# A change to a kernel

A Trainium2 kernel in raw Bass. Each change is traced through the code before it is run; then its result is given, and at the end why.

## The reference

~~~python
import numpy as np
import jax
import jax.numpy as jnp
def _softmax(x, axis=-1):
    return jax.nn.softmax(x, axis=axis)
def _gelu(x):
    return jax.nn.gelu(x, approximate=True)
def _silu(x):
    return jax.nn.silu(x)
def _sigmoid(x):
    return jax.nn.sigmoid(x)
def _layernorm(x, axis=-1, eps=1e-5):
    m = jnp.mean(x, axis=axis, keepdims=True)
    v = jnp.var(x, axis=axis, keepdims=True)
    return (x - m) / jnp.sqrt(v + eps)
def _scatter_add(tgt, idx, src, axis=0):
    return tgt.at[idx].add(src)
def _segment_sum(src, seg, n):
    return jax.ops.segment_sum(src, seg, n)
kernel_name = 'mk_adj_resnorm_d1_adj_64_16c427'
def setup_inputs(seed: int = 0):
    np.random.seed(seed)
    _w = jnp.asarray
    def _rec_inputs():
        import jax
        import jax.numpy as jnp
        _gk = jax.random.key(seed)
        x = -9.806e-05 + 1 * jax.random.normal(jax.random.fold_in(_gk, 1), (8192, 64), jnp.float32)
        _a = jax.random.bernoulli(jax.random.fold_in(_gk, 2), 0.00195312, (8192, 8192))
        _a = jnp.logical_or(_a, jnp.swapaxes(_a, -1, -2))
        _a = jnp.logical_or(_a, jnp.eye(8192, dtype=bool))
        _af = _a.astype(jnp.float32)
        adj = _af
        return x, adj
    x, adj = _rec_inputs()
    def _L0_gnn_setup():
        import jax, jax.numpy as jnp
        import numpy as np
        N, D_IN, D_OUT = (8192, 64, 64)
        MAX_NEIGH = 100
        DECAY = 0.5
        key = jax.random.key(seed)
        k1, k2, k3, k4 = jax.random.split(key, 4)
        stdv = 1.0 / np.sqrt(D_OUT)
        inputs = {'input': jax.random.normal(k1, (N, D_IN), dtype=jnp.float32), 'adj': jax.random.randint(k2, (N, N), 0, 2).astype(jnp.float32), 'weight': jax.random.uniform(k3, (D_IN, D_OUT), minval=-stdv, maxval=stdv, dtype=jnp.float32), 'bias': jax.random.uniform(k4, (D_OUT,), minval=-stdv, maxval=stdv, dtype=jnp.float32)}
        return inputs
    _L0_gnn_all = _L0_gnn_setup()
    _L0_gnn_in = {k: v for k, v in _L0_gnn_all.items() if k in ('weight', 'bias', )}
    del _L0_gnn_all
    return {
        "x": x,
        "adj": adj,
        "L0_gnn_weight": _L0_gnn_in["weight"],
        "L0_gnn_bias": _L0_gnn_in["bias"],
    }
def reference(x, adj, L0_gnn_weight, L0_gnn_bias):
    import jax
    import jax.numpy as jnp
    def _L0_gnn_ref(input, adj, weight, bias):
        import jax, jax.numpy as jnp
        import numpy as np
        N, D_IN, D_OUT = (8192, 64, 64)
        MAX_NEIGH = 100
        DECAY = 0.5
        support = input @ weight
        mask = (adj != 0).astype(support.dtype)
        rank = jnp.cumsum(mask, axis=1)
        deg = rank[:, -1:]
        k = jnp.minimum(deg, float(MAX_NEIGH))
        pos = rank - (deg - k)
        w = mask * jnp.where(pos > 0, DECAY ** (k - pos), 0.0)
        out = w @ support + bias
        return out
    x = _layernorm(x + _L0_gnn_ref(x, adj, L0_gnn_weight, L0_gnn_bias), axis=-1)
    return x
_drawn_inputs = setup_inputs
def setup_inputs(seed=0):
    import zlib
    import numpy as np
    out = dict(_drawn_inputs(seed))
    spreads = {}
    factors = {}
    for name, (base, spread) in spreads.items():
        noise = np.random.default_rng([zlib.crc32(name.encode()), seed]).standard_normal(out[name].shape)
        drawn = base * np.exp(spread * noise) if base else spread * noise
        out[name] = jnp.asarray(drawn.astype(out[name].dtype))
    for name, factor in factors.items():
        out[name] = (out[name] * factor).astype(out[name].dtype)
    return out
~~~

## The kernel

This version passes the check below.

~~~python
def bass_decayed_graph_layernorm(nc, x, adj, weight, bias, out):
    from contextlib import ExitStack
    import concourse.bass as bass
    from concourse import mybir
    fp32, bf16, u16 = mybir.dt.float32, mybir.dt.bfloat16, mybir.dt.uint16
    ALU = mybir.AluOpType
    ACT = mybir.ActivationFunctionType
    P = 128
    N, D = x.shape
    BLOCKS = N // P
    CHAINS = 2
    RUN = 4 * P
    ROWS = CHAINS * RUN
    TILES = ROWS // P
    SLABS = N // ROWS
    GROUP = 4
    RING = 4
    PASS = GROUP * RING
    PASSES = BLOCKS // PASS
    GROUPS = SLABS * BLOCKS // GROUP
    PARTS = 3
    PER_BANK = 2
    BANKS = TILES // PER_BANK
    MAX_NEIGH = 100
    OWN = 128
    SCALE = 2.0 ** (127 - MAX_NEIGH)
    EPS = 1e-5
    NORM_STEPS = 22
    PREP = 8
    PREPS = BLOCKS // PREP
    with ExitStack() as ctx:
        def sb(name, shape, dt):
            return ctx.enter_context(nc.sbuf_tensor(name, shape, dt))
        def pb(name, shape, dt):
            return ctx.enter_context(nc.psum_tensor(name, shape, dt))
        def sem(name):
            return ctx.enter_context(nc.semaphore(name))
        adj_ring = [sb(f"adj_ring{r}", [P, TILES, GROUP * P], fp32) for r in range(RING)]
        x_rows = sb("x_rows", [P, BLOCKS, D], fp32)
        x_bias = sb("x_bias", [P, BLOCKS, D], fp32)
        w_sb = sb("w_sb", [D, D], fp32)
        bias_sb = sb("bias_sb", [P, D], fp32)
        ident_f = sb("ident_f", [P, P], fp32)
        ident_b = sb("ident_b", [P, P], bf16)
        after = sb("after", [P, P], bf16)
        rest = sb("rest", [P, P], bf16)
        zeros = sb("zeros", [P, RUN], bf16)
        x_turned = sb("x_turned", [D, 2, PREP * P], fp32)
        sup_f = sb("sup_f", [P, 2, PREP * D], fp32)
        left_f = sb("left_f", [P, 2, PREP * D], fp32)
        support = sb("support", [P, BLOCKS, PARTS, D], bf16)
        mask = [sb(f"mask{i}", [P, ROWS], bf16) for i in range(4)]
        wts = [[sb(f"wts{c}_{i}", [P, RUN], bf16) for i in range(2)] for c in range(CHAINS)]
        sums = sb("sums", [P, TILES, PARTS, D], fp32)
        weight_bias = sb("weight_bias", [P, 1], fp32)
        y = sb("y", [P, TILES, D], fp32)
        y2 = sb("y2", [P, TILES, D], fp32)
        halves = sb("halves", [P, TILES, D // 2], fp32)
        mean = sb("mean", [P, TILES], fp32)
        inv = sb("inv", [P, TILES], fp32)
        one_dth = sb("one_dth", [P, TILES], fp32)
        eps = sb("eps", [P, TILES], fp32)
        minus_half = sb("minus_half", [P, TILES], fp32)
        result = sb("result", [P, TILES, D], fp32)
        turned = [pb(f"turned{i}", [P, ROWS], bf16) for i in range(2)]
        count = [pb(f"count{c}", [P, RUN], fp32) for c in range(CHAINS)]
        acc = [pb(f"acc{b}", [P, RUN], fp32) for b in range(BANKS)]
        consts_made = sem("consts_made")
        const_steps = sem("const_steps")
        small_loaded = sem("small_loaded")
        x_loaded = sem("x_loaded")
        x_transposed = sem("x_transposed")
        x_copied = sem("x_copied")
        sup_summed = sem("sup_summed")
        sup_copied = sem("sup_copied")
        sup_steps = sem("sup_steps")
        sup_split = sem("sup_split")
        adj_loaded = [sem(f"adj_loaded{r}") for r in range(RING)]
        block_turned = sem("block_turned")
        mask_ready = sem("mask_ready")
        counted = [sem(f"counted{c}") for c in range(CHAINS)]
        wts_ready = [sem(f"wts_ready{c}") for c in range(CHAINS)]
        slab_summed = sem("slab_summed")
        sums_copied = sem("sums_copied")
        norm_steps = sem("norm_steps")
        stored = sem("stored")
        block = ctx.enter_context(nc.Block())
        @block.sync
        def _(sp):
            sp.dma_start(w_sb[:, :], weight).then_inc(small_loaded, 16)
            sp.dma_start(bias_sb[:, :], bias.rearrange("(a d) -> a d", a=1).broadcast_to([P, D]))\
              .then_inc(small_loaded, 16)
            sp.dma_start(x_rows[:, :, :], x.rearrange("(t p) d -> p t d", p=P)).then_inc(x_loaded, 16)
            adj_tiles = adj.rearrange("(s t p) c -> s p t c", p=P, t=TILES)
            def load(r, slab, first_col):
                return sp.dma_start(adj_ring[r][:, :, :],
                             adj_tiles[bass.ds(slab, 1), :, :, bass.ds(first_col, GROUP * P)]
                             .rearrange("s p t c -> (s p) t c")).then_inc(adj_loaded[r], 16)
            def load_pass(slab, q):
                turned_before = sp.snap((slab * PASSES + q) * PASS - PASS)
                last_col = sp.snap(N - q * (PASS * P))
                for r in range(RING):
                    last_turned = sp.to_reg(turned_before + (r + 1) * GROUP)
                    load(r, slab, last_col - (r + 1) * (GROUP * P)).wait_op(
                        block_turned, last_turned, "sem-ge")
            for r in range(RING):
                load(r, 0, N - (r + 1) * (GROUP * P))
            with sp.Fori(1, PASSES) as q:
                load_pass(0, q)
            with sp.Fori(1, SLABS) as slab:
                with sp.Fori(0, PASSES) as q:
                    load_pass(slab, q)
        @block.gpsimd
        def _(pool):
            pool.memset(ident_f[:, :], 0.0).then_inc(const_steps, 1)
            pool.memset(after[:, :], 0.0).then_inc(const_steps, 1)
            pool.memset(rest[:, :], -1.0).then_inc(const_steps, 1)
            pool.memset(zeros[:, :], 0.0).then_inc(const_steps, 1)
            pool.memset(minus_half[:, :], -0.5).then_inc(const_steps, 1)
            pool.memset(one_dth[:, :], 1.0 / D).then_inc(const_steps, 1)
            pool.memset(eps[:, :], EPS).then_inc(const_steps, 1)
            pool.wait_ge(const_steps, 7)
            pool.affine_select(out=ident_f[:, :], in_=ident_f[:, :], compare_op=ALU.not_equal, fill=1.0,
                               base=0, pattern=[[-1, P]], channel_multiplier=1).then_inc(const_steps, 1)
            pool.affine_select(out=after[:, :], in_=after[:, :], compare_op=ALU.is_ge, fill=-1.0,
                               base=0, pattern=[[1, P]], channel_multiplier=-1).then_inc(const_steps, 1)
            pool.affine_select(out=rest[:, :], in_=rest[:, :], compare_op=ALU.is_ge, fill=0.0,
                               base=0, pattern=[[1, P]], channel_multiplier=-1).then_inc(const_steps, 1)
            pool.wait_ge(const_steps, 10)
            pool.affine_select(out=after[:, :], in_=after[:, :], compare_op=ALU.not_equal,
                               fill=float(OWN), base=0, pattern=[[-1, P]], channel_multiplier=1)\
                .then_inc(const_steps, 1)
            pool.affine_select(out=rest[:, :], in_=rest[:, :], compare_op=ALU.not_equal,
                               fill=-1.0 - OWN, base=0, pattern=[[-1, P]], channel_multiplier=1)\
                .then_inc(const_steps, 1)
            pool.tensor_copy(ident_b[:, :], ident_f[:, :]).then_inc(const_steps, 1)
            pool.wait_ge(const_steps, 13)
            pool.memset(y[:, :, :], 0.0).then_inc(consts_made, 1)
            pool.wait_ge(small_loaded, 32)
            pool.wait_ge(x_loaded, 16)
            pool.tensor_tensor(x_bias[:, :, :], x_rows[:, :, :],
                               bias_sb[:, :].rearrange("p (a d) -> p a d", a=1).broadcast_to([P, BLOCKS, D]),
                               ALU.add).then_inc(norm_steps, 1)
            out_tiles = out.rearrange("(s t p) d -> s p t d", p=P, t=TILES)
            def spread(a):
                return a.rearrange("p (t a) -> p t a", a=1).broadcast_to([P, TILES, D])
            def add_halves(total, values, step):
                half = D // 2
                while half > 1:
                    step(pool.tensor_tensor(halves[:, :, 0:half], values[:, :, 0:half],
                                            values[:, :, half:2 * half], ALU.add))
                    values, half = halves, half // 2
                step(pool.tensor_tensor(total[:, :].rearrange("p (t a) -> p t a", a=1), values[:, :, 0:1],
                                        values[:, :, 1:2], ALU.add))
            def norm(slab):
                before = pool.snap(slab * NORM_STEPS + 1)
                steps = [0]
                def step(instruction):
                    instruction.then_inc(norm_steps, 1)
                    steps[0] += 1
                    pool.wait_ge(norm_steps, before + steps[0])
                pool.wait_ge(norm_steps, before)
                pool.wait_ge(sums_copied, (slab + 1) * BANKS)
                step(pool.tensor_tensor(y[:, :, :], sums[:, :, 2, :], sums[:, :, 1, :], ALU.add))
                step(pool.tensor_tensor(y[:, :, :], y[:, :, :], sums[:, :, 0, :], ALU.add))
                step(pool.tensor_tensor(y[:, :, :], y[:, :, :], x_bias[:, bass.ds(slab * TILES, TILES), :],
                                        ALU.add))
                add_halves(mean, y, step)
                step(pool.tensor_tensor(mean[:, :], mean[:, :], one_dth[:, :], ALU.mult))
                step(pool.tensor_tensor(y[:, :, :], y[:, :, :], spread(mean[:, :]), ALU.subtract))
                step(pool.tensor_tensor(y2[:, :, :], y[:, :, :], y[:, :, :], ALU.mult))
                add_halves(inv, y2, step)
                step(pool.tensor_tensor(inv[:, :], inv[:, :], one_dth[:, :], ALU.mult))
                step(pool.tensor_tensor(inv[:, :], inv[:, :], eps[:, :], ALU.add))
                step(pool.tensor_tensor(inv[:, :], inv[:, :], minus_half[:, :], ALU.pow))
                step(pool.tensor_tensor(result[:, :, :], y[:, :, :], spread(inv[:, :]), ALU.mult))
                assert steps[0] == NORM_STEPS
                pool.dma_start(out_tiles[bass.ds(slab, 1), :, :, :].rearrange("s p t d -> (s p) t d"),
                               result[:, :, :]).then_inc(stored, 16)
                pool.wait_ge(stored, (slab + 1) * 16)
            with pool.Fori(0, SLABS) as slab:
                norm(slab)
        @block.scalar
        def _(act):
            for s in range(PREPS):
                for h in range(2):
                    act.wait_ge(x_transposed, 2 * s + h + 1)
                    if h == 0 and s >= 2:
                        act.wait_ge(sup_summed, s - 1)
                    act.activation(x_turned[:, s % 2, h * RUN:(h + 1) * RUN], acc[h][0:D, :], ACT.Copy)\
                       .then_inc(x_copied, 1)
                act.wait_ge(sup_summed, s + 1)
                if s >= 2:
                    act.wait_ge(sup_split, s - 1)
                act.activation(sup_f[:, s % 2, :], acc[2 + s % 2][:, :], ACT.Copy, scale=SCALE)\
                   .then_inc(sup_copied, 1)
                act.activation(support[:, s * PREP:(s + 1) * PREP, 0, :],
                               acc[2 + s % 2][:, :].rearrange("p (t d) -> p t d", d=D), ACT.Copy, scale=SCALE)\
                   .then_inc(sup_copied, 1)
            def weigh(c, k, done):
                act.wait_ge(counted[c], done + (k + 1))
                act.activation(wts[c][k % 2][:, :].bitcast(u16), count[c][:, :], ACT.Relu,
                               scale=128.0, bias=weight_bias[:, 0:1]).then_inc(wts_ready[c], 1)
            with act.Fori(0, SLABS) as slab:
                with act.Fori(0, PASSES) as q:
                    done = act.snap((slab * PASSES + q) * PASS)
                    for k in range(PASS):
                        for c in range(CHAINS):
                            weigh(c, k, done)
                act.wait_ge(slab_summed, slab + 1)
                act.wait_ge(norm_steps, slab * NORM_STEPS + 1)
                for b in range(BANKS):
                    act.activation(sums[:, b * PER_BANK:(b + 1) * PER_BANK, :, :],
                                   acc[b][:, 0:PER_BANK * PARTS * D]
                                   .rearrange("p (t s d) -> p t s d", t=PER_BANK, s=PARTS),
                                   ACT.Copy).then_inc(sums_copied, 1)
        @block.vector
        def _(dve):
            dve.memset(weight_bias[:, :], 128.0 * (MAX_NEIGH - OWN)).then_inc(consts_made, 1)
            for s in range(PREPS):
                tiles = support[:, s * PREP:(s + 1) * PREP, :, :]
                f = sup_f[:, s % 2, :].rearrange("p (t d) -> p t d", d=D)
                left = left_f[:, s % 2, :].rearrange("p (t d) -> p t d", d=D)
                dve.wait_ge(sup_copied, 2 * s + 2)
                dve.tensor_tensor(left, f, tiles[:, :, 0, :], ALU.subtract).then_inc(sup_steps, 1)
                dve.wait_ge(sup_steps, 2 * s + 1)
                dve.tensor_copy(tiles[:, :, 1, :], left).then_inc(sup_steps, 1)
                dve.wait_ge(sup_steps, 2 * s + 2)
                dve.tensor_tensor(tiles[:, :, 2, :], left, tiles[:, :, 1, :], ALU.subtract)\
                   .then_inc(sup_split, 1)
            with dve.Fori(0, SLABS * PASSES) as step:
                done = dve.snap(step * PASS)
                for k in range(PASS):
                    dve.wait_ge(block_turned, done + (k + 1))
                    dve.tensor_scalar(mask[k % 4][:, :], turned[k % 2][:, :], 0.0, None, ALU.not_equal)\
                       .then_inc(mask_ready, 1)
        @block.tensor
        def _(pe):
            mm = nc.tensor.matmul
            pe.wait_ge(consts_made, 2)
            pe.wait_ge(small_loaded, 32)
            pe.wait_ge(x_loaded, 16)
            def turn_x(s):
                for h in range(2):
                    if s >= 1:
                        pe.wait_ge(x_copied, 2 * s - 1 + h)
                    for t in range(PREP // 2):
                        last = nc.tensor.transpose(acc[h][0:D, t * P:(t + 1) * P],
                                                   x_rows[:, s * PREP + h * (PREP // 2) + t, :],
                                                   ident_f[:, :])
                    last.then_inc(x_transposed, 1)
            turn_x(0)
            for s in range(PREPS):
                if s + 1 < PREPS:
                    turn_x(s + 1)
                pe.wait_ge(x_copied, 2 * s + 2)
                if s >= 2:
                    pe.wait_ge(sup_copied, 2 * s - 2)
                for t in range(PREP):
                    last = mm(acc[2 + s % 2][:, t * D:(t + 1) * D], x_turned[:, s % 2, t * P:(t + 1) * P],
                              w_sb[:, :], start=True, stop=True)
                last.then_inc(sup_summed, 1)
            def turn(k, loads, first):
                r, b = k // GROUP % RING, k % GROUP
                if first == 0 and b == 0:
                    pe.wait_ge(adj_loaded[r], loads)
                upper = adj_ring[r][:, :, :].bitcast(bf16)
                col = (GROUP - 1 - b) * 2 * P
                for t in range(first, first + TILES // 2):
                    last = nc.tensor.transpose(turned[k % 2][:, t * P:(t + 1) * P],
                                               upper[:, t, col + 1:col + 2 * P:2], ident_b[:, :])
                if first:
                    last.then_inc(block_turned, 1)
            def count_after(c, k, done):
                if c == 0:
                    pe.wait_ge(mask_ready, done + (k + 1))
                mm(count[c][:, :], after[:, :], mask[k % 4][:, c * RUN:(c + 1) * RUN], start=False,
                   stop=True, skip_group_check=True).then_inc(counted[c], 1)
            def count_rest_and_add_up(c, k, done, blk):
                pe.wait_ge(wts_ready[c], done + (k + 1))
                mm(count[c][:, :], rest[:, :], mask[k % 4][:, c * RUN:(c + 1) * RUN], start=False,
                   stop=True, skip_group_check=True)
                for t in range(RUN // P):
                    tile = c * (RUN // P) + t
                    at = tile % PER_BANK * PARTS * D
                    last = mm(acc[tile // PER_BANK][:, at:at + PARTS * D], wts[c][k % 2][:, t * P:(t + 1) * P],
                              support[:, bass.ds(blk, 1), :, :].rearrange("p b s d -> p (b s d)"),
                              start=False, stop=True, skip_group_check=True)
                return last
            def start_slab(slab):
                for c in range(CHAINS):
                    last = mm(count[c][:, :], zeros[:, 0:P], zeros[:, :], start=True, stop=True,
                              skip_group_check=True)
                if slab is not None:
                    last.then_inc(slab_summed, 1)
                    pe.wait_ge(sums_copied, slab * BANKS)
                else:
                    pe.wait_ge(sup_copied, 2 * PREPS)
                for b in range(BANKS):
                    mm(acc[b][:, :], zeros[:, 0:P], zeros[:, :], start=True, stop=True, skip_group_check=True)
            def one_pass(slab, q, final=False):
                n = pe.snap(slab * PASSES + q)
                done = pe.snap(n * PASS)
                loads = pe.snap((n + 1) * 16)
                first_blk = pe.snap((BLOCKS - 1) - q * PASS)
                def ahead(k, first):
                    if k < PASS:
                        turn(k, loads, first)
                    elif not final:
                        turn(k - PASS, loads + 16, first)
                count_after(0, 0, done)
                for k in range(PASS):
                    blk = pe.snap(first_blk - k)
                    ahead(k + 2, 0)
                    count_after(1, k, done)
                    count_rest_and_add_up(0, k, done, blk)
                    ahead(k + 2, TILES // 2)
                    if k + 1 < PASS:
                        count_after(0, k + 1, done)
                    last = count_rest_and_add_up(1, k, done, blk)
                return last
            for k in range(2):
                for first in (0, TILES // 2):
                    turn(k, 16, first)
            pe.wait_ge(sup_split, PREPS)
            start_slab(None)
            with pe.Fori(0, SLABS - 1) as slab:
                with pe.Fori(0, PASSES) as q:
                    one_pass(slab, q)
                start_slab(slab + 1)
            with pe.Fori(0, PASSES - 1) as q:
                one_pass(SLABS - 1, q)
            one_pass(SLABS - 1, PASSES - 1, final=True).then_inc(slab_summed, 1)
def kernel(**inputs):
    import concourse.bacc as bacc
    import numpy as np
    from concourse import mybir
    from concourse.bass_utils import run_bass_kernel_spmd
    nc = bacc.Bacc("TRN2", target_bir_lowering=False, num_devices=1)
    arrays, args = {}, []
    for name in ("x", "adj", "L0_gnn_weight", "L0_gnn_bias"):
        a = np.ascontiguousarray(inputs[name])
        arrays[f"in_{name}"] = a
        args.append(nc.dram_tensor(f"in_{name}", a.shape, mybir.dt.from_np(a.dtype), kind="ExternalInput").ap())
    args.append(nc.dram_tensor("out_0", inputs["x"].shape, mybir.dt.float32, kind="ExternalOutput").ap())
    bass_decayed_graph_layernorm(nc, *args)
    return run_bass_kernel_spmd(nc, [arrays], core_ids=[0]).results[0]["out_0"]
~~~

## The check

Each version is built for the chip and then run in the instruction-level simulator with its race detector on. The run must end, and the outputs must be finite and agree with the reference within bounds. A version can fail by a data race, a semaphore race, a deadlock, NaN or inf, wrong values, a read of memory that it has not written, or a refusal by the build. The simulator fills memory that was never written with NaN and refuses most reads of bytes that still belong to an earlier tile.

## Change 1, to the kernel above

~~~diff
--- before.py
+++ after.py
@@ -1,23 +1,23 @@
-def bass_decayed_graph_layernorm(nc, x, adj, weight, bias, out):
+def bass_decayed_graph_layernorm(nc, x, x_columns, adj_blocks, weight, bias, out):
     from contextlib import ExitStack
     import concourse.bass as bass
     from concourse import mybir
     fp32, bf16, u16 = mybir.dt.float32, mybir.dt.bfloat16, mybir.dt.uint16
     ALU = mybir.AluOpType
     ACT = mybir.ActivationFunctionType
+    AX = mybir.AxisListType
     P = 128
     N, D = x.shape
     BLOCKS = N // P
+    SLABS, GROUPS, _, GROUP, ROWS = adj_blocks.shape
     CHAINS = 2
-    RUN = 4 * P
-    ROWS = CHAINS * RUN
+    RUN = ROWS // CHAINS
     TILES = ROWS // P
-    SLABS = N // ROWS
-    GROUP = 4
+    RUN_TILES = RUN // P
     RING = 4
     PASS = GROUP * RING
     PASSES = BLOCKS // PASS
-    GROUPS = SLABS * BLOCKS // GROUP
+    MASKS = 8
     PARTS = 3
     PER_BANK = 2
     BANKS = TILES // PER_BANK
@@ -25,9 +25,9 @@
     OWN = 128
     SCALE = 2.0 ** (127 - MAX_NEIGH)
     EPS = 1e-5
-    NORM_STEPS = 22
-    PREP = 8
+    PREP = RUN // D
     PREPS = BLOCKS // PREP
+    NORM_STEPS = 10
     with ExitStack() as ctx:
         def sb(name, shape, dt):
             return ctx.enter_context(nc.sbuf_tensor(name, shape, dt))
@@ -35,76 +35,73 @@
             return ctx.enter_context(nc.psum_tensor(name, shape, dt))
         def sem(name):
             return ctx.enter_context(nc.semaphore(name))
-        adj_ring = [sb(f"adj_ring{r}", [P, TILES, GROUP * P], fp32) for r in range(RING)]
-        x_rows = sb("x_rows", [P, BLOCKS, D], fp32)
-        x_bias = sb("x_bias", [P, BLOCKS, D], fp32)
+        adj_ring = [sb(f"adj_ring{r}", [P, GROUP, ROWS], fp32) for r in range(RING)]
+        mask = [sb(f"mask{i}", [P, ROWS], bf16) for i in range(MASKS)]
+        wts = [[sb(f"wts{c}_{i}", [P, RUN], bf16) for i in range(2)] for c in range(CHAINS)]
+        x_cols = sb("x_cols", [D, N], fp32)
         w_sb = sb("w_sb", [D, D], fp32)
-        bias_sb = sb("bias_sb", [P, D], fp32)
-        ident_f = sb("ident_f", [P, P], fp32)
-        ident_b = sb("ident_b", [P, P], bf16)
+        sup_f = sb("sup_f", [P, 2, PREP * D], fp32)
+        left_f = sb("left_f", [P, 2, PREP * D], fp32)
+        support = sb("support", [P, BLOCKS, PARTS, D], bf16)
         after = sb("after", [P, P], bf16)
         rest = sb("rest", [P, P], bf16)
         zeros = sb("zeros", [P, RUN], bf16)
-        x_turned = sb("x_turned", [D, 2, PREP * P], fp32)
-        sup_f = sb("sup_f", [P, 2, PREP * D], fp32)
-        left_f = sb("left_f", [P, 2, PREP * D], fp32)
-        support = sb("support", [P, BLOCKS, PARTS, D], bf16)
-        mask = [sb(f"mask{i}", [P, ROWS], bf16) for i in range(4)]
-        wts = [[sb(f"wts{c}_{i}", [P, RUN], bf16) for i in range(2)] for c in range(CHAINS)]
+        ones = sb("ones", [P, RUN], bf16)
+        seed = sb("seed", [P, P], bf16)
+        x_bias = sb("x_bias", [P, BLOCKS, D], fp32)
+        bias_sb = sb("bias_sb", [P, D], fp32)
         sums = sb("sums", [P, TILES, PARTS, D], fp32)
-        weight_bias = sb("weight_bias", [P, 1], fp32)
         y = sb("y", [P, TILES, D], fp32)
         y2 = sb("y2", [P, TILES, D], fp32)
-        halves = sb("halves", [P, TILES, D // 2], fp32)
         mean = sb("mean", [P, TILES], fp32)
+        var = sb("var", [P, TILES], fp32)
         inv = sb("inv", [P, TILES], fp32)
-        one_dth = sb("one_dth", [P, TILES], fp32)
-        eps = sb("eps", [P, TILES], fp32)
         minus_half = sb("minus_half", [P, TILES], fp32)
         result = sb("result", [P, TILES, D], fp32)
-        turned = [pb(f"turned{i}", [P, ROWS], bf16) for i in range(2)]
         count = [pb(f"count{c}", [P, RUN], fp32) for c in range(CHAINS)]
         acc = [pb(f"acc{b}", [P, RUN], fp32) for b in range(BANKS)]
-        consts_made = sem("consts_made")
-        const_steps = sem("const_steps")
-        small_loaded = sem("small_loaded")
+        spare = [pb(f"spare{b}", [P, RUN], fp32) for b in range(2)]
+        prep_bank = spare + count + acc
+        ones_made = sem("ones_made")
+        tri_steps = sem("tri_steps")
+        tri_made = sem("tri_made")
+        w_loaded = sem("w_loaded")
+        cols_loaded = sem("cols_loaded")
+        bias_loaded = sem("bias_loaded")
         x_loaded = sem("x_loaded")
-        x_transposed = sem("x_transposed")
-        x_copied = sem("x_copied")
         sup_summed = sem("sup_summed")
         sup_copied = sem("sup_copied")
         sup_steps = sem("sup_steps")
         sup_split = sem("sup_split")
         adj_loaded = [sem(f"adj_loaded{r}") for r in range(RING)]
-        block_turned = sem("block_turned")
         mask_ready = sem("mask_ready")
+        mask_used = sem("mask_used")
         counted = [sem(f"counted{c}") for c in range(CHAINS)]
         wts_ready = [sem(f"wts_ready{c}") for c in range(CHAINS)]
         slab_summed = sem("slab_summed")
         sums_copied = sem("sums_copied")
         norm_steps = sem("norm_steps")
+        inverted = sem("inverted")
         stored = sem("stored")
         block = ctx.enter_context(nc.Block())
         @block.sync
         def _(sp):
-            sp.dma_start(w_sb[:, :], weight).then_inc(small_loaded, 16)
+            sp.dma_start(w_sb[:, :], weight).then_inc(w_loaded, 16)
+            sp.dma_start(x_cols[:, :], x_columns).then_inc(cols_loaded, 16)
+            def load(r, slab, group):
+                return sp.dma_start(adj_ring[r][:, :, :],
+                                    adj_blocks[bass.ds(slab, 1), bass.ds(group, 1), :, :, :]
+                                    .rearrange("s g p b r -> (s g p) b r")).then_inc(adj_loaded[r], 16)
+            def load_pass(slab, q):
+                before = sp.snap((slab * PASSES + q) * PASS - PASS)
+                for r in range(RING):
+                    compared = sp.to_reg(before + (r + 1) * GROUP)
+                    load(r, slab, q * RING + r).wait_op(mask_ready, compared, "sem-ge")
+            for r in range(RING):
+                load(r, 0, r)
             sp.dma_start(bias_sb[:, :], bias.rearrange("(a d) -> a d", a=1).broadcast_to([P, D]))\
-              .then_inc(small_loaded, 16)
-            sp.dma_start(x_rows[:, :, :], x.rearrange("(t p) d -> p t d", p=P)).then_inc(x_loaded, 16)
-            adj_tiles = adj.rearrange("(s t p) c -> s p t c", p=P, t=TILES)
-            def load(r, slab, first_col):
-                return sp.dma_start(adj_ring[r][:, :, :],
-                             adj_tiles[bass.ds(slab, 1), :, :, bass.ds(first_col, GROUP * P)]
-                             .rearrange("s p t c -> (s p) t c")).then_inc(adj_loaded[r], 16)
-            def load_pass(slab, q):
-                turned_before = sp.snap((slab * PASSES + q) * PASS - PASS)
-                last_col = sp.snap(N - q * (PASS * P))
-                for r in range(RING):
-                    last_turned = sp.to_reg(turned_before + (r + 1) * GROUP)
-                    load(r, slab, last_col - (r + 1) * (GROUP * P)).wait_op(
-                        block_turned, last_turned, "sem-ge")
-            for r in range(RING):
-                load(r, 0, N - (r + 1) * (GROUP * P))
+              .then_inc(bias_loaded, 16)
+            sp.dma_start(x_bias[:, :, :], x.rearrange("(t p) d -> p t d", p=P)).then_inc(x_loaded, 16)
             with sp.Fori(1, PASSES) as q:
                 load_pass(0, q)
             with sp.Fori(1, SLABS) as slab:
@@ -112,101 +109,59 @@
                     load_pass(slab, q)
         @block.gpsimd
         def _(pool):
-            pool.memset(ident_f[:, :], 0.0).then_inc(const_steps, 1)
-            pool.memset(after[:, :], 0.0).then_inc(const_steps, 1)
-            pool.memset(rest[:, :], -1.0).then_inc(const_steps, 1)
-            pool.memset(zeros[:, :], 0.0).then_inc(const_steps, 1)
-            pool.memset(minus_half[:, :], -0.5).then_inc(const_steps, 1)
-            pool.memset(one_dth[:, :], 1.0 / D).then_inc(const_steps, 1)
-            pool.memset(eps[:, :], EPS).then_inc(const_steps, 1)
-            pool.wait_ge(const_steps, 7)
-            pool.affine_select(out=ident_f[:, :], in_=ident_f[:, :], compare_op=ALU.not_equal, fill=1.0,
-                               base=0, pattern=[[-1, P]], channel_multiplier=1).then_inc(const_steps, 1)
+            pool.memset(zeros[:, :], 0.0).then_inc(ones_made, 1)
+            pool.memset(ones[:, :], 1.0).then_inc(ones_made, 1)
+            pool.memset(seed[:, :], (MAX_NEIGH - OWN) / P).then_inc(ones_made, 1)
+            pool.memset(after[:, :], 0.0).then_inc(tri_steps, 1)
+            pool.memset(rest[:, :], -1.0).then_inc(tri_steps, 1)
+            pool.wait_ge(tri_steps, 2)
             pool.affine_select(out=after[:, :], in_=after[:, :], compare_op=ALU.is_ge, fill=-1.0,
-                               base=0, pattern=[[1, P]], channel_multiplier=-1).then_inc(const_steps, 1)
+                               base=0, pattern=[[1, P]], channel_multiplier=-1).then_inc(tri_steps, 1)
             pool.affine_select(out=rest[:, :], in_=rest[:, :], compare_op=ALU.is_ge, fill=0.0,
-                               base=0, pattern=[[1, P]], channel_multiplier=-1).then_inc(const_steps, 1)
-            pool.wait_ge(const_steps, 10)
+                               base=0, pattern=[[1, P]], channel_multiplier=-1).then_inc(tri_steps, 1)
+            pool.wait_ge(tri_steps, 4)
             pool.affine_select(out=after[:, :], in_=after[:, :], compare_op=ALU.not_equal,
                                fill=float(OWN), base=0, pattern=[[-1, P]], channel_multiplier=1)\
-                .then_inc(const_steps, 1)
+                .then_inc(tri_made, 1)
             pool.affine_select(out=rest[:, :], in_=rest[:, :], compare_op=ALU.not_equal,
                                fill=-1.0 - OWN, base=0, pattern=[[-1, P]], channel_multiplier=1)\
-                .then_inc(const_steps, 1)
-            pool.tensor_copy(ident_b[:, :], ident_f[:, :]).then_inc(const_steps, 1)
-            pool.wait_ge(const_steps, 13)
-            pool.memset(y[:, :, :], 0.0).then_inc(consts_made, 1)
-            pool.wait_ge(small_loaded, 32)
+                .then_inc(tri_made, 1)
+            pool.memset(minus_half[:, :], -0.5).then_inc(tri_steps, 1)
+            pool.wait_ge(tri_steps, 5)
+            pool.wait_ge(bias_loaded, 16)
             pool.wait_ge(x_loaded, 16)
-            pool.tensor_tensor(x_bias[:, :, :], x_rows[:, :, :],
+            pool.tensor_tensor(x_bias[:, :, :], x_bias[:, :, :],
                                bias_sb[:, :].rearrange("p (a d) -> p a d", a=1).broadcast_to([P, BLOCKS, D]),
                                ALU.add).then_inc(norm_steps, 1)
             out_tiles = out.rearrange("(s t p) d -> s p t d", p=P, t=TILES)
-            def spread(a):
-                return a.rearrange("p (t a) -> p t a", a=1).broadcast_to([P, TILES, D])
-            def add_halves(total, values, step):
-                half = D // 2
-                while half > 1:
-                    step(pool.tensor_tensor(halves[:, :, 0:half], values[:, :, 0:half],
-                                            values[:, :, half:2 * half], ALU.add))
-                    values, half = halves, half // 2
-                step(pool.tensor_tensor(total[:, :].rearrange("p (t a) -> p t a", a=1), values[:, :, 0:1],
-                                        values[:, :, 1:2], ALU.add))
-            def norm(slab):
+            with pool.Fori(0, SLABS) as slab:
                 before = pool.snap(slab * NORM_STEPS + 1)
-                steps = [0]
-                def step(instruction):
-                    instruction.then_inc(norm_steps, 1)
-                    steps[0] += 1
-                    pool.wait_ge(norm_steps, before + steps[0])
-                pool.wait_ge(norm_steps, before)
-                pool.wait_ge(sums_copied, (slab + 1) * BANKS)
-                step(pool.tensor_tensor(y[:, :, :], sums[:, :, 2, :], sums[:, :, 1, :], ALU.add))
-                step(pool.tensor_tensor(y[:, :, :], y[:, :, :], sums[:, :, 0, :], ALU.add))
-                step(pool.tensor_tensor(y[:, :, :], y[:, :, :], x_bias[:, bass.ds(slab * TILES, TILES), :],
-                                        ALU.add))
-                add_halves(mean, y, step)
-                step(pool.tensor_tensor(mean[:, :], mean[:, :], one_dth[:, :], ALU.mult))
-                step(pool.tensor_tensor(y[:, :, :], y[:, :, :], spread(mean[:, :]), ALU.subtract))
-                step(pool.tensor_tensor(y2[:, :, :], y[:, :, :], y[:, :, :], ALU.mult))
-                add_halves(inv, y2, step)
-                step(pool.tensor_tensor(inv[:, :], inv[:, :], one_dth[:, :], ALU.mult))
-                step(pool.tensor_tensor(inv[:, :], inv[:, :], eps[:, :], ALU.add))
-                step(pool.tensor_tensor(inv[:, :], inv[:, :], minus_half[:, :], ALU.pow))
-                step(pool.tensor_tensor(result[:, :, :], y[:, :, :], spread(inv[:, :]), ALU.mult))
-                assert steps[0] == NORM_STEPS
+                pool.wait_ge(norm_steps, before + (NORM_STEPS - 1))
+                pool.tensor_tensor(inv[:, :], var[:, :], minus_half[:, :], ALU.pow).then_inc(inverted, 1)
+                pool.wait_ge(norm_steps, before + NORM_STEPS)
                 pool.dma_start(out_tiles[bass.ds(slab, 1), :, :, :].rearrange("s p t d -> (s p) t d"),
                                result[:, :, :]).then_inc(stored, 16)
-                pool.wait_ge(stored, (slab + 1) * 16)
-            with pool.Fori(0, SLABS) as slab:
-                norm(slab)
+            pool.wait_ge(stored, 16 * SLABS)
         @block.scalar
         def _(act):
             for s in range(PREPS):
-                for h in range(2):
-                    act.wait_ge(x_transposed, 2 * s + h + 1)
-                    if h == 0 and s >= 2:
-                        act.wait_ge(sup_summed, s - 1)
-                    act.activation(x_turned[:, s % 2, h * RUN:(h + 1) * RUN], acc[h][0:D, :], ACT.Copy)\
-                       .then_inc(x_copied, 1)
                 act.wait_ge(sup_summed, s + 1)
                 if s >= 2:
                     act.wait_ge(sup_split, s - 1)
-                act.activation(sup_f[:, s % 2, :], acc[2 + s % 2][:, :], ACT.Copy, scale=SCALE)\
+                act.activation(sup_f[:, s % 2, :], prep_bank[s][:, :], ACT.Copy, scale=SCALE)\
                    .then_inc(sup_copied, 1)
-                act.activation(support[:, s * PREP:(s + 1) * PREP, 0, :],
-                               acc[2 + s % 2][:, :].rearrange("p (t d) -> p t d", d=D), ACT.Copy, scale=SCALE)\
+                first = BLOCKS - (s + 1) * PREP
+                act.activation(support[:, first:first + PREP, 0, :],
+                               prep_bank[s][:, :].rearrange("p (t d) -> p t d", d=D), ACT.Copy, scale=SCALE)\
                    .then_inc(sup_copied, 1)
-            def weigh(c, k, done):
-                act.wait_ge(counted[c], done + (k + 1))
-                act.activation(wts[c][k % 2][:, :].bitcast(u16), count[c][:, :], ACT.Relu,
-                               scale=128.0, bias=weight_bias[:, 0:1]).then_inc(wts_ready[c], 1)
             with act.Fori(0, SLABS) as slab:
                 with act.Fori(0, PASSES) as q:
                     done = act.snap((slab * PASSES + q) * PASS)
                     for k in range(PASS):
                         for c in range(CHAINS):
-                            weigh(c, k, done)
+                            act.wait_ge(counted[c], done + (k + 1))
+                            act.activation(wts[c][k % 2][:, :].bitcast(u16), count[c][:, :], ACT.Relu,
+                                           scale=128.0).then_inc(wts_ready[c], 1)
                 act.wait_ge(slab_summed, slab + 1)
                 act.wait_ge(norm_steps, slab * NORM_STEPS + 1)
                 for b in range(BANKS):
@@ -216,9 +171,9 @@
                                    ACT.Copy).then_inc(sums_copied, 1)
         @block.vector
         def _(dve):
-            dve.memset(weight_bias[:, :], 128.0 * (MAX_NEIGH - OWN)).then_inc(consts_made, 1)
-            for s in range(PREPS):
-                tiles = support[:, s * PREP:(s + 1) * PREP, :, :]
+            def split(s):
+                first = BLOCKS - (s + 1) * PREP
+                tiles = support[:, first:first + PREP, :, :]
                 f = sup_f[:, s % 2, :].rearrange("p (t d) -> p t d", d=D)
                 left = left_f[:, s % 2, :].rearrange("p (t d) -> p t d", d=D)
                 dve.wait_ge(sup_copied, 2 * s + 2)
@@ -228,120 +183,154 @@
                 dve.wait_ge(sup_steps, 2 * s + 2)
                 dve.tensor_tensor(tiles[:, :, 2, :], left, tiles[:, :, 1, :], ALU.subtract)\
                    .then_inc(sup_split, 1)
-            with dve.Fori(0, SLABS * PASSES) as step:
-                done = dve.snap(step * PASS)
+            def compare(k):
+                dve.tensor_scalar(mask[k % MASKS][:, :], adj_ring[k // GROUP][:, k % GROUP, :], 0.0, None,
+                                  ALU.not_equal).then_inc(mask_ready, 1)
+            def compare_pass(slab, q):
+                n = dve.snap(slab * PASSES + q)
+                used_before = dve.snap(n * PASS - MASKS)
                 for k in range(PASS):
-                    dve.wait_ge(block_turned, done + (k + 1))
-                    dve.tensor_scalar(mask[k % 4][:, :], turned[k % 2][:, :], 0.0, None, ALU.not_equal)\
-                       .then_inc(mask_ready, 1)
+                    if k % GROUP == 0:
+                        dve.wait_ge(adj_loaded[k // GROUP], (n + 1) * 16)
+                    dve.wait_ge(mask_used, used_before + (k + 1))
+                    compare(k)
+            def norm(slab):
+                before = dve.snap(slab * NORM_STEPS + 1)
+                steps = [0]
+                def step(instruction):
+                    instruction.then_inc(norm_steps, 1)
+                    steps[0] += 1
+                    if steps[0] < NORM_STEPS:
+                        dve.wait_ge(norm_steps, before + steps[0])
+                def spread(a):
+                    return a[:, :].rearrange("p (t a) -> p t a", a=1).broadcast_to([P, TILES, D])
+                tt = dve.tensor_tensor
+                dve.wait_ge(norm_steps, before)
+                dve.wait_ge(sums_copied, (slab + 1) * BANKS)
+                step(tt(y[:, :, :], sums[:, :, 2, :], sums[:, :, 1, :], ALU.add))
+                step(tt(y[:, :, :], y[:, :, :], sums[:, :, 0, :], ALU.add))
+                step(tt(y[:, :, :], y[:, :, :], x_bias[:, bass.ds(slab * TILES, TILES), :], ALU.add))
+                step(dve.tensor_reduce(mean[:, :], y[:, :, :], AX.X, ALU.add))
+                step(dve.tensor_scalar(mean[:, :], mean[:, :], 1.0 / D, None, ALU.mult))
+                step(tt(y[:, :, :], y[:, :, :], spread(mean), ALU.subtract))
+                step(tt(y2[:, :, :], y[:, :, :], y[:, :, :], ALU.mult))
+                step(dve.tensor_reduce(var[:, :], y2[:, :, :], AX.X, ALU.add))
+                step(dve.tensor_scalar(var[:, :], var[:, :], 1.0 / D, EPS, ALU.mult, ALU.add))
+                dve.wait_ge(inverted, slab + 1)
+                if not isinstance(slab, int) or slab > 0:
+                    dve.wait_ge(stored, slab * 16)
+                step(tt(result[:, :, :], y[:, :, :], spread(inv), ALU.mult))
+                assert steps[0] == NORM_STEPS
+            for k in range(PASS):
+                if k % GROUP == 0:
+                    dve.wait_ge(adj_loaded[k // GROUP], 16)
+                if k >= MASKS:
+                    dve.wait_ge(mask_used, k - MASKS + 1)
+                compare(k)
+                if k < PREPS:
+                    split(k)
+            with dve.Fori(1, PASSES) as q:
+                compare_pass(0, q)
+            compare_pass(1, 0)
+            norm(0)
+            with dve.Fori(1, PASSES) as q:
+                compare_pass(1, q)
+            with dve.Fori(2, SLABS) as slab:
+                compare_pass(slab, 0)
+                norm(slab - 1)
+                with dve.Fori(1, PASSES) as q:
+                    compare_pass(slab, q)
+            norm(SLABS - 1)
         @block.tensor
         def _(pe):
             mm = nc.tensor.matmul
-            pe.wait_ge(consts_made, 2)
-            pe.wait_ge(small_loaded, 32)
-            pe.wait_ge(x_loaded, 16)
-            def turn_x(s):
-                for h in range(2):
-                    if s >= 1:
-                        pe.wait_ge(x_copied, 2 * s - 1 + h)
-                    for t in range(PREP // 2):
-                        last = nc.tensor.transpose(acc[h][0:D, t * P:(t + 1) * P],
-                                                   x_rows[:, s * PREP + h * (PREP // 2) + t, :],
-                                                   ident_f[:, :])
-                    last.then_inc(x_transposed, 1)
-            turn_x(0)
+            pe.wait_ge(w_loaded, 16)
+            pe.wait_ge(cols_loaded, 16)
             for s in range(PREPS):
-                if s + 1 < PREPS:
-                    turn_x(s + 1)
-                pe.wait_ge(x_copied, 2 * s + 2)
-                if s >= 2:
-                    pe.wait_ge(sup_copied, 2 * s - 2)
                 for t in range(PREP):
-                    last = mm(acc[2 + s % 2][:, t * D:(t + 1) * D], x_turned[:, s % 2, t * P:(t + 1) * P],
+                    tile = BLOCKS - (s + 1) * PREP + t
+                    last = mm(prep_bank[s][:, t * D:(t + 1) * D], x_cols[:, tile * P:(tile + 1) * P],
                               w_sb[:, :], start=True, stop=True)
                 last.then_inc(sup_summed, 1)
-            def turn(k, loads, first):
-                r, b = k // GROUP % RING, k % GROUP
-                if first == 0 and b == 0:
-                    pe.wait_ge(adj_loaded[r], loads)
-                upper = adj_ring[r][:, :, :].bitcast(bf16)
-                col = (GROUP - 1 - b) * 2 * P
-                for t in range(first, first + TILES // 2):
-                    last = nc.tensor.transpose(turned[k % 2][:, t * P:(t + 1) * P],
-                                               upper[:, t, col + 1:col + 2 * P:2], ident_b[:, :])
-                if first:
-                    last.then_inc(block_turned, 1)
-            def count_after(c, k, done):
-                if c == 0:
-                    pe.wait_ge(mask_ready, done + (k + 1))
-                mm(count[c][:, :], after[:, :], mask[k % 4][:, c * RUN:(c + 1) * RUN], start=False,
-                   stop=True, skip_group_check=True).then_inc(counted[c], 1)
-            def count_rest_and_add_up(c, k, done, blk):
-                pe.wait_ge(wts_ready[c], done + (k + 1))
-                mm(count[c][:, :], rest[:, :], mask[k % 4][:, c * RUN:(c + 1) * RUN], start=False,
-                   stop=True, skip_group_check=True)
-                for t in range(RUN // P):
-                    tile = c * (RUN // P) + t
-                    at = tile % PER_BANK * PARTS * D
-                    last = mm(acc[tile // PER_BANK][:, at:at + PARTS * D], wts[c][k % 2][:, t * P:(t + 1) * P],
-                              support[:, bass.ds(blk, 1), :, :].rearrange("p b s d -> p (b s d)"),
-                              start=False, stop=True, skip_group_check=True)
-                return last
+            pe.wait_ge(ones_made, 3)
+            pe.wait_ge(tri_made, 2)
             def start_slab(slab):
+                if isinstance(slab, int):
+                    pe.wait_ge(sup_copied, 2 * PREPS)
                 for c in range(CHAINS):
-                    last = mm(count[c][:, :], zeros[:, 0:P], zeros[:, :], start=True, stop=True,
+                    last = mm(count[c][:, :], seed[:, :], ones[:, :], start=True, stop=True,
                               skip_group_check=True)
-                if slab is not None:
+                if not isinstance(slab, int):
                     last.then_inc(slab_summed, 1)
                     pe.wait_ge(sums_copied, slab * BANKS)
-                else:
-                    pe.wait_ge(sup_copied, 2 * PREPS)
                 for b in range(BANKS):
                     mm(acc[b][:, :], zeros[:, 0:P], zeros[:, :], start=True, stop=True, skip_group_check=True)
-            def one_pass(slab, q, final=False):
-                n = pe.snap(slab * PASSES + q)
-                done = pe.snap(n * PASS)
-                loads = pe.snap((n + 1) * 16)
+            def one_pass(slab, q, first=False):
+                done = pe.snap((slab * PASSES + q) * PASS)
                 first_blk = pe.snap((BLOCKS - 1) - q * PASS)
-                def ahead(k, first):
-                    if k < PASS:
-                        turn(k, loads, first)
-                    elif not final:
-                        turn(k - PASS, loads + 16, first)
-                count_after(0, 0, done)
+                def count_after(c, k):
+                    if c == 0:
+                        pe.wait_ge(mask_ready, done + (k + 1))
+                    mm(count[c][:, :], after[:, :], mask[k % MASKS][:, c * RUN:(c + 1) * RUN],
+                       start=False, stop=True, skip_group_check=True).then_inc(counted[c], 1)
+                def count_rest_and_add_up(c, k, blk):
+                    pe.wait_ge(wts_ready[c], done + (k + 1))
+                    last = mm(count[c][:, :], rest[:, :], mask[k % MASKS][:, c * RUN:(c + 1) * RUN],
+                              start=False, stop=True, skip_group_check=True)
+                    if c == CHAINS - 1:
+                        last.then_inc(mask_used, 1)
+                    if first and c == 0 and k % PREP == 0:
+                        pe.wait_ge(sup_split, k // PREP + 1)
+                    for t in range(RUN_TILES):
+                        tile = c * RUN_TILES + t
+                        at = tile % PER_BANK * PARTS * D
+                        last = mm(acc[tile // PER_BANK][:, at:at + PARTS * D],
+                                  wts[c][k % 2][:, t * P:(t + 1) * P],
+                                  support[:, bass.ds(blk, 1), :, :].rearrange("p b s d -> p (b s d)"),
+                                  start=False, stop=True, skip_group_check=True)
+                    return last
+                count_after(0, 0)
                 for k in range(PASS):
                     blk = pe.snap(first_blk - k)
-                    ahead(k + 2, 0)
-                    count_after(1, k, done)
-                    count_rest_and_add_up(0, k, done, blk)
-                    ahead(k + 2, TILES // 2)
+                    count_after(1, k)
+                    count_rest_and_add_up(0, k, blk)
                     if k + 1 < PASS:
-                        count_after(0, k + 1, done)
-                    last = count_rest_and_add_up(1, k, done, blk)
+                        count_after(0, k + 1)
+                    last = count_rest_and_add_up(1, k, blk)
                 return last
-            for k in range(2):
-                for first in (0, TILES // 2):
-                    turn(k, 16, first)
+            start_slab(0)
+            one_pass(0, 0, first=True)
             pe.wait_ge(sup_split, PREPS)
-            start_slab(None)
-            with pe.Fori(0, SLABS - 1) as slab:
+            with pe.Fori(1, PASSES) as q:
+                one_pass(0, q)
+            with pe.Fori(1, SLABS) as slab:
+                start_slab(slab)
                 with pe.Fori(0, PASSES) as q:
                     one_pass(slab, q)
-                start_slab(slab + 1)
-            with pe.Fori(0, PASSES - 1) as q:
-                one_pass(SLABS - 1, q)
-            one_pass(SLABS - 1, PASSES - 1, final=True).then_inc(slab_summed, 1)
+            mm(spare[0][:, 0:P], zeros[:, 0:P], zeros[:, 0:P], start=True, stop=True)\
+                .then_inc(slab_summed, 1)
 def kernel(**inputs):
     import concourse.bacc as bacc
     import numpy as np
     from concourse import mybir
     from concourse.bass_utils import run_bass_kernel_spmd
+    P, GROUP, ROWS = 128, 4, 1024
+    x, adj = np.asarray(inputs["x"]), np.asarray(inputs["adj"])
+    n = x.shape[0]
+    adj_blocks = adj.T.reshape(n // (P * GROUP), GROUP, P, n // ROWS, ROWS)[::-1, ::-1].transpose(3, 0, 2, 1, 4)
+    laid_out = {
+        "x": x,
+        "x_columns": x.T,
+        "adj_blocks": adj_blocks,
+        "weight": np.asarray(inputs["L0_gnn_weight"]),
+        "bias": np.asarray(inputs["L0_gnn_bias"]),
+    }
     nc = bacc.Bacc("TRN2", target_bir_lowering=False, num_devices=1)
     arrays, args = {}, []
-    for name in ("x", "adj", "L0_gnn_weight", "L0_gnn_bias"):
-        a = np.ascontiguousarray(inputs[name])
+    for name, a in laid_out.items():
+        a = np.ascontiguousarray(a)
         arrays[f"in_{name}"] = a
         args.append(nc.dram_tensor(f"in_{name}", a.shape, mybir.dt.from_np(a.dtype), kind="ExternalInput").ap())
-    args.append(nc.dram_tensor("out_0", inputs["x"].shape, mybir.dt.float32, kind="ExternalOutput").ap())
+    args.append(nc.dram_tensor("out_0", x.shape, mybir.dt.float32, kind="ExternalOutput").ap())
     bass_decayed_graph_layernorm(nc, *args)
     return run_bass_kernel_spmd(nc, [arrays], core_ids=[0]).results[0]["out_0"]
~~~

### Trace

1. Hunks in order.
 - Arguments: `x_columns` and `adj_blocks` arrive, shapes come from `adj_blocks.shape`, `MASKS = 8`, `PREP = RUN // D`, `NORM_STEPS = 10`.
 - Buffers: the ring becomes [P, GROUP, ROWS]. `x_cols`, `ones`, `seed`, `var` arrive. `turned`, identities, `x_rows`, `x_turned`, `weight_bias`, `halves`, `one_dth`, `eps` go. `spare` and `prep_bank` arrive.
 - Semaphores: `mask_used`, `inverted`, `tri_*`, `ones_made` and split load semaphores arrive; `block_turned` goes.
 - Sync: loads wait on `mask_ready`.
 - Pool: constants, in-place `x_bias`, only the pow and the store.
 - Scalar: prep from `prep_bank[s]`, Relu without bias.
 - Vector: compares from SBUF, interleaved `split`, the norm.
 - Tensor: no transposes, seeded counts, new slab start, final spare matmul.
 - Host: transposed and reversed layout.

2. Shapes. The host array is (8, 16, 128, 4, 1024), so SLABS=8, GROUP=4, ROWS=1024, RUN=512, TILES=8, PREP=8, PREPS=8, PASS=16, PASSES=4, BANKS=4. PSUM holds 2 count + 4 acc + 2 spare = 8 banks of 2 KiB, exactly the chip's eight. SBUF per partition: ring 65536, masks 16384, x_cols 32768, support 24576, x_bias 16384, the rest about 28 KB: near 184 KB, well below about 208 KiB.

3. Does the layout keep the column order? `adj.T.reshape(16,4,128,8,1024)[::-1, ::-1]` puts columns 8064..8191 at group 0, b=0, with p ascending. The kernel pairs k=0 with `first_blk` = 63, and k=5 (group 1, b=1) with 58. Group 1 reversed is original group 14, b=1 reversed is 2, giving block 14*4+2 = 58. Rows stay slab*1024 + t*128 + p, as `out_tiles` expects.

4. Does the seed replace the bias? `(MAX_NEIGH - OWN) / P` = -28/128 = -0.21875, exact in bf16. Over 128 partitions times 1.0 it gives -28. A set entry has count -28 + 128 - later = 100 - later. Relu with scale 128 gives bf16 bits for 2^(100-later-127), and SCALE 2^27 restores 2^-later. An absent entry is negative and becomes 0. `after` + `rest` is -1 everywhere (128-129 on the diagonal), so the running count is right. At later=100 the value is 0, matching the cutoff.

5. Constants. `tri_steps` reaches 2 before the first selects, 4 before the second, 5 for `minus_half`. `ones_made` is awaited at 3 and `tri_made` at 2 by the PE before `start_slab(0)`. The removed `weight_bias` had one reader, also removed. `x_bias` is filled by DMA, awaited at 16, then added in place. `y` loses its memset, but its first norm step writes all of it.

6. Prep. s=0 writes `prep_bank[0]`, blocks 56..63; s=7 writes acc[3], blocks 0..7. Each s owns a bank, so no reuse wait is needed between s. Each column range gets a single `start=True` matmul; clearing the bank's bits leaves data alone, as the Trainium skill's PSUM page states. `sup_f[s % 2]` at s=2 waits `sup_split` 1, after split 0 read it. `left_f` follows through `sup_copied`. Count and acc banks are reused in `start_slab(0)` after `sup_copied` 16, all prep reads done.

7. Is support read early? In the first pass, k=0 waits `sup_split` 1 (blocks 63..56), k=8 waits 2 (55..48), and `PREPS` is awaited before q=1. Closed.

8. Could prep deadlock? Vector does compare(0..7) without `mask_used`, with split(k) after each. Scalar s waits `sup_summed` s+1 and, from s=2 on, split s-2. `start_slab(0)` needs only the 16 copies. At k=8 vector waits `mask_used` 1, which the PE gives after block 0. It proceeds.

9. Mask ring. Global block K waits K-7 uses: K=8 waits 1; K=64 (n=4, k=0) waits 57; K=511 waits 504. `mask_used` is on the chain-1 rest matmul, the last reader of that mask; earlier readers are earlier matmuls, and the TensorE page says matmuls complete in program order. Closed.

10. Adjacency ring. The load of pass n, slot r waits `mask_ready` (n-1)*16+4(r+1): n=1, r=0 waits 4; n=31, r=3 waits 496. That covers the four compares of the slot. Vector waits `adj_loaded[r]` (n+1)*16. One load is in flight per semaphore, so partial DMA increments cannot mix. Group indices run 0..15.

11. Weights and counts. ACT writes `wts[0][k % 2]` after `counted[0]` k+1, whose matmul follows add-up (0,k-1), hence also k-2's reads. Chain 1 is the same. The rest matmul waits `wts_ready`, so ACT has left the count bank before the PE writes it. With bias omitted, Relu takes the builder's default, nothing undefined in the printed buffers; this default is an unseen line.

12. Slab turnover. `start_slab(1)` seeds counts after `wts_ready` 64 for both chains, increments `slab_summed` to 1, waits `sums_copied` 4, then clears acc. Slab 7 waits 28. The last increment, on the `spare[0]` matmul, makes 8 and completes after all acc matmuls. Its bank's prep readers ended at `sup_copied` 16.

13. Can the delayed norm block? `compare_pass(1, 0)` needs up to 72 uses, so PE must enter slab 1, needing 4 copies; ACT needs `norm_steps` 1, from pool's add. For slab 2, ACT needs 11 before copying slab 1; norm(0) ran after `compare_pass(1, 0)`. At the end ACT needs 71, and norm(6) ran after `compare_pass(7, 0)`. No cycle.

14. Norm count: three adds, reduce, scale, subtract, square, reduce, scale+eps, multiply: 10. Pool's pow waits before+9, when `var` is written; vector waits `inverted` slab+1. Next `inv` write follows the previous result step. Each dependent step has its wait. The result multiply for slab s waits `stored` 16s; norm(0) has nothing to wait for, norm(7) waits 112. Pool issues the store after before+10. `norm_steps` has two incrementers, but vector waits for pool's 1 first.

15. Operands. Reduce [P,8,64] along X into [P,8] fp32 is a free-axis reduction; vector inputs all start at partition 0; pool never touches PSUM. `snap` on plain integers already occurred in the old final pass. The argument order of `tensor_reduce` is not printed, a small leftover risk.

16. Weighing: no fault follows from the lines. The riskiest new access is the vector write of `mask[k % MASKS]` against PE reads, closed by `dve.wait_ge(mask_used, used_before + (k + 1))`; next is acc reuse after prep, closed by `pe.wait_ge(sup_copied, 2 * PREPS)`. The forecast is a pass.

Verdict before the run: it passes the check (chance of passing: 87 in 100).

### Result

The version passed the check.

## Why change 1 passed

A near version failed with a data race:

~~~text
PsumBankConflict: PSUM bank conflict (core 0): PE WRITE(count0) and the earlier Activation READ(count0) both use PSUM bank 0, partitions 0-31, and nothing orders them: the earlier instruction is Activation instruction #6 and engine PE is only synchronized with Activation instructions through #0.
Prior Instruction I-224 : ACT Activation out=[dt.bfloat16@support_set+7680:[[12288, 128], [192, 8], [1, 64]]] in=[dt.float32@count0_set:[[512, 128], [1, 512]], 0, 134217728, 0] func=ActivationFunctionType.Copy  update:S[sup_copied]++1
[cut]
~~~

From that version to this one:

~~~diff
--- before.py
+++ after.py
@@ -256,10 +256,10 @@
             pe.wait_ge(tri_made, 2)
             def start_slab(slab):
+                if isinstance(slab, int):
+                    pe.wait_ge(sup_copied, 2 * PREPS)
                 for c in range(CHAINS):
                     last = mm(count[c][:, :], seed[:, :], ones[:, :], start=True, stop=True,
                               skip_group_check=True)
-                if isinstance(slab, int):
-                    pe.wait_ge(sup_copied, 2 * PREPS)
-                else:
+                if not isinstance(slab, int):
                     last.then_inc(slab_summed, 1)
                     pe.wait_ge(sums_copied, slab * BANKS)
~~~

The easiest place to break is the reuse of prep banks. `prep_bank = spare + count + acc` makes `prep_bank[2]` the bank of `count0`, which Activation reads twice at s=2. `start_slab(0)` then seeds that bank with `mm(count[c][:, :], seed[:, :], ones[:, :], start=True, ...)`. In this version `pe.wait_ge(sup_copied, 2 * PREPS)` stands before the seed, so all 16 Activation copies are complete first.

The near version had the same wait after the seeding loop. It protected the `acc` clears and all that follows them, but not the seeds. Until then PE had waited on two DMA semaphores and on Pool's `ones_made` and `tri_made`, none of them Activation's, which matches "only synchronized with Activation instructions through #0".

The message names the pair. Activation #6 is the second copy of s=2. Its output offset 7680 is block 40 times 192, and `first` at s=2 is 64 - 24 = 40. The rule comes from the message and the Trainium skill's PSUM page: two engines on one bank and quadrant need an order. That page reports a hardware collision error when the accesses overlap; the near version on a chip is not run.

The trace in hindsight. The forecast was right. Step 6 decided it: it placed the reuse of both count and acc banks after `sup_copied` 16. Recounted: 72 uses in step 13, waits of 57 and 504 in step 9, 496 in step 10, 112 in step 14, and about 184 KB in step 2 (183680 bytes). Step 16 ranked the mask ring first and named only acc for the prep reuse, although the near version broke on `count0`. Step 11 rested on the unprinted default bias of `activation`, and step 15 on the unprinted argument order of `tensor_reduce`; the pass settles both for the build and simulator.

To carry over. When a change borrows accumulator banks for a prologue, check that PE waits for the prologue's last reader before the first matmul into each borrowed bank, the seeding ones included, and not merely before the later clears.
